# A change to a kernel

A Trainium2 kernel in Tile for eight cores. Each change is traced through the code before it is run; then its result is given, and at the end why.

## The inputs

From the reference program:

~~~python
kernel_name = 'mk_conv_seq_d1_conv_nchw512_372756'
_drawn_inputs = setup_float32
def setup_float32(seed: int = 0):
    np.random.seed(seed)
    _w = jnp.asarray
    def _rec_inputs():
        import jax
        import jax.numpy as jnp
        _gk = jax.random.key(0)
        x = 7.22e-05 + 1 * jax.random.normal(jax.random.fold_in(_gk, 1), (16, 512, 32, 32), jnp.float32)
        return x
    x = _rec_inputs()
    def _L0_conv_setup():
        import jax, jax.numpy as jnp
        import numpy as np
        NUM_GROUPS = 32
        EPS = 1e-06
        NUM_HEADS = 8
        def group_norm32(x, gamma, beta):
            b, c, h, w = x.shape
            xf = x.astype(jnp.float32).reshape(b, NUM_GROUPS, -1)
            mean = xf.mean(axis=-1, keepdims=True)
            var = xf.var(axis=-1, keepdims=True)
            xn = ((xf - mean) * jax.lax.rsqrt(var + EPS)).reshape(b, c, h, w)
            xn = xn * gamma[None, :, None, None] + beta[None, :, None, None]
            return xn.astype(x.dtype)
        key = jax.random.key(0)
        ks = jax.random.split(key, 4)
        b, c, h, w = (16, 512, 32, 32)
        x = jax.random.normal(ks[0], (b, c, h, w), dtype=jnp.float32)
        w_qkv = jax.random.normal(ks[1], (3 * c, c), dtype=jnp.float32) * (1.0 / np.sqrt(c))
        b_qkv = jnp.zeros((3 * c,), dtype=jnp.float32)
        w_proj = jax.random.normal(ks[2], (c, c), dtype=jnp.float32) * (1.0 / np.sqrt(c))
        b_proj = jnp.zeros((c,), dtype=jnp.float32)
        gamma = jnp.ones((c,), dtype=jnp.float32)
        beta = jnp.zeros((c,), dtype=jnp.float32)
        return {'x': x, 'w_qkv': w_qkv, 'b_qkv': b_qkv, 'w_proj': w_proj, 'b_proj': b_proj, 'gamma': gamma, 'beta': beta}
    _L0_conv_all = _L0_conv_setup()
    _L0_conv_in = {k: v for k, v in _L0_conv_all.items() if k in ('w_qkv', 'b_qkv', 'w_proj', 'b_proj', 'gamma', 'beta', )}
    del _L0_conv_all
    return {
        "x": x,
        "L0_conv_w_qkv": _L0_conv_in["w_qkv"],
        "L0_conv_b_qkv": _L0_conv_in["b_qkv"],
        "L0_conv_w_proj": _L0_conv_in["w_proj"],
        "L0_conv_b_proj": _L0_conv_in["b_proj"],
        "L0_conv_gamma": _L0_conv_in["gamma"],
        "L0_conv_beta": _L0_conv_in["beta"],
    }
def setup_float32(seed=0):
    import zlib
    import numpy as np
    out = dict(_drawn_inputs(seed))
    spreads = {'L0_conv_b_qkv': (0.0, 0.1),
     'L0_conv_b_proj': (0.0, 0.1),
     'L0_conv_gamma': (1.0, 0.2),
     'L0_conv_beta': (0.0, 0.1)}
    factors = {}
    for name, (base, spread) in spreads.items():
        noise = np.random.default_rng([zlib.crc32(name.encode()), seed]).standard_normal(out[name].shape)
        drawn = base * np.exp(spread * noise) if base else spread * noise
        out[name] = jnp.asarray(drawn.astype(out[name].dtype))
    for name, factor in factors.items():
        out[name] = (out[name] * factor).astype(out[name].dtype)
    return out
def setup_inputs():
    return {k: jnp.asarray(v).astype(jnp.bfloat16) for k, v in setup_float32(0).items()}
~~~

## The kernel

This version passes the check below.

~~~python
import concourse.bass as bass
import concourse.tile as tile
from concourse import mybir
from concourse.masks import make_identity
from concourse.libnrt import PhysicalAddress
from concourse.kernels.custom_comms.operand import get_peer_info
BF = mybir.dt.bfloat16
F32 = mybir.dt.float32
ACT = mybir.ActivationFunctionType
OP = mybir.AluOpType
ET = mybir.EngineType
L2P = {PhysicalAddress.from_phys(p).to_logical(): PhysicalAddress.from_phys(p) for p in range(128)}
NB = 2
NT = 4
HW = 1024
SCALE = 0.125
EPS = 1e-6
SLICES = {0: [(0, 512), (512, 512)], 1: [(0, 512), (512, 256), (768, 128), (896, 128)]}
def input_shard_spec():
    return {"x": (("core_a", "core_b", "hbm"), None, None, None)}
class Step:
    __slots__ = ("b", "si", "n0", "ns", "pair", "ms", "unit")
class Unit:
    __slots__ = ("b", "si", "n0", "ns", "pair", "steps", "idx", "ptiles")
def build_units():
    units = []
    for b in range(NB):
        combos = []
        for si, (n0, ns) in enumerate(SLICES[b]):
            for pair in range(4):
                combos.append((si, n0, ns, pair))
        for si, n0, ns, pair in combos:
            u = Unit()
            u.b, u.si, u.n0, u.ns, u.pair, u.idx = b, si, n0, ns, pair, len(units)
            u.steps = []
            u.ptiles = {}
            units.append(u)
    steps = []
    for u in units:
        per = 512 // u.ns
        for m0 in range(0, 8, per):
            s = Step()
            s.b, s.si, s.n0, s.ns, s.pair, s.unit = u.b, u.si, u.n0, u.ns, u.pair, u
            s.ms = list(range(m0, m0 + per))
            u.steps.append(len(steps))
            steps.append(s)
    return units, steps
def kernel(tc, ins, outs):
    nc = tc.nc
    out = outs[0]
    x, wqkv, bqkv = ins["x"], ins["L0_conv_w_qkv"], ins["L0_conv_b_qkv"]
    wproj, bproj = ins["L0_conv_w_proj"], ins["L0_conv_b_proj"]
    gamma, beta = ins["L0_conv_gamma"], ins["L0_conv_beta"]
    units, steps = build_units()
    pieces = [(b, si, n0, ns) for b in range(NB) for si, (n0, ns) in enumerate(SLICES[b])]
    land = {}
    for b, si, n0, ns in pieces:
        land[b, si] = nc.dram_tensor(f"land_{b}_{si}", [8, 128, NT * ns], BF)
    from contextlib import ExitStack
    with ExitStack() as st:
        def pool(name, bufs=1, **kw):
            return st.enter_context(tc.tile_pool(name=name, bufs=bufs, **kw))
        const = pool("const")
        psS = pool("psS", 2, space=bass.MemoryType.PSUM)
        psA = pool("psA", 1, space=bass.MemoryType.PSUM)
        psM = pool("psM", 2, space=bass.MemoryType.PSUM)
        ppool = pool("ppool", 34)
        work = pool("work", 2)
        opool = pool("opool", 3)
        xs = [const.tile([128, NT, HW], BF, name=f"x{b}") for b in range(NB)]
        xn = [const.tile([128, NT, HW], BF, name=f"xn{b}") for b in range(NB)]
        wT = const.tile([128, NT, 1536], BF, name="wT")
        wpT = const.tile([128, NT, 512], BF, name="wpT")
        qk = [[const.tile([128, 2, HW], BF, name=f"qk{b}_{p}") for p in range(4)] for b in range(NB)]
        vv = [[const.tile([128, 8, 65], BF, name=f"v{b}_{m}") for m in range(8)] for b in range(NB)]
        ident = const.tile([128, 128], BF, name="ident")
        gmat = const.tile([128, 128], F32, name="gmat")
        par = const.tile([24, 128], BF, name="par")
        parT = const.tile([128, 24], F32, name="parT")
        bvb = const.tile([128, 512], BF, name="bvb")
        rzall = const.tile([128, 128], F32, name="rzall")
        def xsrc(b, t):
            return x[b, t * 128:(t + 1) * 128].rearrange("p h w -> p (h w)")
        for t in range(NT):
            nc.sync.dma_start(out=xs[0][:, t], in_=xsrc(0, t))
        nc.gpsimd.dma_start(out=par[0:4], in_=gamma.rearrange("(t p) -> t p", p=128))
        nc.gpsimd.dma_start(out=par[4:8], in_=beta.rearrange("(t p) -> t p", p=128))
        nc.gpsimd.dma_start(out=par[8:12], in_=bproj.rearrange("(t p) -> t p", p=128))
        nc.gpsimd.dma_start(out=par[12:24], in_=bqkv.rearrange("(t p) -> t p", p=128))
        for k in range(NT):
            nc.sync.dma_start(out=wT[:, k, 0:1024], in_=wqkv[0:1024, k * 128:(k + 1) * 128], transpose=True)
        for k in range(NT):
            nc.sync.dma_start(out=wT[:, k, 1024:1536], in_=wqkv[1024:1536, k * 128:(k + 1) * 128], transpose=True)
        for k in range(NT):
            nc.sync.dma_start(out=wpT[:, k, :], in_=wproj[:, k * 128:(k + 1) * 128], transpose=True)
        nc.sync.dma_start(out=bvb[:], in_=bqkv[1024:1536].rearrange("(a n) -> a n", a=1).to_broadcast([128, 512]))
        nc.sync.dma_start(out=xs[1][:], in_=x[1].rearrange("(t p) h w -> p t (h w)", p=128))
        st.enter_context(tc.manual_schedule(engines={ET.PE, ET.DVE, ET.Activation, ET.Pool}))
        make_identity(nc, ident[:])
        nc.gpsimd.memset(gmat[:], 1.0 / 16)
        nc.gpsimd.affine_select(out=gmat[:].rearrange("p (g j) -> p g j", j=16), in_=gmat[:].rearrange("p (g j) -> p g j", j=16),
                                pattern=[[-16, 8], [0, 16]], compare_op=OP.is_ge, fill=0.0, base=0, channel_multiplier=1)
        nc.gpsimd.affine_select(out=gmat[:].rearrange("p (g j) -> p g j", j=16), in_=gmat[:].rearrange("p (g j) -> p g j", j=16),
                                pattern=[[16, 8], [0, 16]], compare_op=OP.is_ge, fill=0.0, base=15, channel_multiplier=-1)
        for b in range(NB):
            for m in range(8):
                nc.gpsimd.memset(vv[b][m][:, :, 64:65], 1.0)
        def mm_tile(shape, dtype, name):
            return psM.tile(shape, dtype, name=name, tag="mm")
        ptp = mm_tile([128, 24], BF, "ptp")
        nc.tensor.transpose(ptp[:], par[:], ident[0:24, 0:24])
        nc.vector.tensor_copy(parT[:], ptp[:])
        gT, bT, bpT, bqT = parT[:, 0:4], parT[:, 4:8], parT[:, 8:12], parT[:, 12:24]
        ab = [None, None]
        st2s = [const.tile([128, NT, 2], F32, name=f"st2_{b}") for b in range(NB)]
        abt = [const.tile([128, 2, NT], F32, name=f"ab{b}") for b in range(NB)]
        def stat_tile(b, t):
            def go():
                if b == 0 and t == 1:
                    junk = work.tile([128, HW], BF, name="junk")
                    nc.scalar.activation(junk[:], xs[b][:, t], ACT.Identity, scale=1.0 / HW, accum_out=st2s[b][:, t, 0:1])
                    nc.scalar.activation(junk[:], xs[b][:, t], ACT.Square, scale=1.0 / 32, accum_out=st2s[b][:, t, 1:2])
                    return
                bs = work.tile([128, 2, 6], F32, name="bs")
                for h in range(2):
                    nc.vector.bn_stats(bs[:, h], xs[b][:, t, h * 512:(h + 1) * 512])
                nc.vector.bn_aggr(st2s[b][:, t], bs[:].rearrange("p a f -> p (a f)"))
                mt = st2s[b][:, t, 0:1]
                nc.vector.scalar_tensor_tensor(st2s[b][:, t, 1:2], mt, mt, st2s[b][:, t, 1:2], op0=OP.mult, op1=OP.add)
            return go
        def stat_fin(b):
            st2 = st2s[b]
            gp = mm_tile([128, NT, 2], F32, "gp")
            nc.tensor.matmul(gp[:].rearrange("p t k -> p (t k)"), gmat[:], st2[:].rearrange("p t k -> p (t k)"), start=True, stop=True)
            gs = work.tile([128, NT, 2], F32, name="gs")
            nc.vector.tensor_copy(gs[:], gp[:])
            var = work.tile([128, NT], F32, name="var")
            nc.vector.tensor_tensor(var[:], gs[:, :, 0], gs[:, :, 0], op=OP.mult)
            nc.vector.tensor_tensor(var[:], gs[:, :, 1], var[:], op=OP.subtract)
            nc.vector.tensor_scalar(var[:], var[:], 0.0, EPS, op0=OP.max, op1=OP.add)
            rstd = work.tile([128, NT], F32, name="rstd")
            ri = rstd[:].bitcast(mybir.dt.int32)
            nc.vector.tensor_scalar(ri, var[:].bitcast(mybir.dt.int32), 1, None, op0=OP.logical_shift_right)
            nc.vector.tensor_scalar(ri, ri, -1, 0x5F3759DF, op0=OP.mult, op1=OP.add)
            tmp = work.tile([128, NT], F32, name="tmp")
            for _ in range(3):
                nc.vector.tensor_tensor(tmp[:], rstd[:], rstd[:], op=OP.mult)
                nc.vector.scalar_tensor_tensor(tmp[:], tmp[:], -0.5, var[:], op0=OP.mult, op1=OP.mult)
                nc.vector.scalar_tensor_tensor(rstd[:], tmp[:], 1.5, rstd[:], op0=OP.add, op1=OP.mult)
            a, bb = abt[b][:, 0], abt[b][:, 1]
            nc.vector.tensor_tensor(a, rstd[:], gT, op=OP.mult)
            nc.vector.tensor_tensor(bb, gs[:, :, 0], a, op=OP.mult)
            nc.vector.tensor_tensor(bb, bT, bb, op=OP.subtract)
        def xnorm(b, t):
            a, bb = abt[b][:, 0], abt[b][:, 1]
            if b == 0 and t == 1:
                nc.scalar.activation(xn[b][:, t], xs[b][:, t], ACT.Identity, bias=bb[:, t:t + 1], scale=a[:, t:t + 1])
            elif b == 0:
                nc.vector.tensor_scalar(xn[b][:, t], xs[b][:, t], a[:, t:t + 1], bb[:, t:t + 1], op0=OP.mult, op1=OP.add)
            else:
                nc.gpsimd.tensor_scalar(xn[b][:, t], xs[b][:, t], a[:, t:t + 1], bb[:, t:t + 1], op0=OP.mult, op1=OP.add)
        for t in range(NT):
            stat_tile(0, t)()
        stat_fin(0)
        for t in (0, 2, 3, 1):
            xnorm(0, t)
        KORD = (0, 2, 3, 1)
        def f_qk(b, pair, which, half):
            def go():
                ps = mm_tile([128, 512], F32, "qkps")
                ot = which * 4 + pair
                for k in KORD:
                    nc.tensor.matmul(ps[:], wT[:, k, ot * 128:(ot + 1) * 128], xn[b][:, k, half * 512:(half + 1) * 512],
                                     start=(k == KORD[0]), stop=(k == KORD[-1]))
                nc.vector.tensor_scalar(qk[b][pair][:, which, half * 512:(half + 1) * 512], ps[:], bqT[:, ot:ot + 1], None, op0=OP.add)
            return go
        def f_v(b, m):
            def go():
                ps = mm_tile([128, 512], F32, "vps")
                for k in range(NT):
                    nc.tensor.matmul(ps[:], xn[b][:, k, m * 128:(m + 1) * 128], wT[:, k, 1024:1536],
                                     start=(k == 0), stop=(k == NT - 1))
                nc.vector.tensor_tensor(vv[b][m][:, :, 0:64], ps[:].rearrange("p (h d) -> p h d", d=64),
                                        bvb[:].rearrange("p (h d) -> p h d", d=64), op=OP.add)
            return go
        o_tiles = {}
        oT_tiles = {}
        avs = {}
        zoff = [0]
        avbank = psA.tile([128, 2, 512], F32, name="avbank")
        slot = [0]
        def f_av(u, e, j):
            nt = u.ns // 128
            grp = min(2, nt)
            def go():
                jj = j % grp
                av = avbank[:, :, slot[0] * 130:(slot[0] + 1) * 130]
                for m in range(8):
                    pt, off = u.ptiles[m]
                    for r in range(2):
                        nc.tensor.matmul(av[:, r, jj * 65:(jj + 1) * 65], pt[64 * r:64 * r + 64, e, off + j * 128: off + (j + 1) * 128],
                                         vv[u.b][m][64 * r:64 * r + 64, u.pair * 2 + e, :], start=(m == 0), stop=(m == 7))
                if jj == grp - 1:
                    slot[0] = (slot[0] + 1) % 3
                    z0 = zoff[0]
                    zoff[0] += grp
                    rz = rzall[:, z0:z0 + grp]
                    os = work.tile([128, grp, 65], F32, name="os", tag="os")
                    osf = os[:].rearrange("p n d -> p (n d)")
                    nc.vector.tensor_copy(osf, av[:, 0, 0:grp * 65])
                    nc.vector.tensor_tensor(osf, osf, av[:, 1, 0:grp * 65], op=OP.add)
                    nc.vector.reciprocal(rz, os[:, :, 64])
                    if u.idx not in o_tiles:
                        o_tiles[u.idx] = opool.tile([128, nt, 128], BF, name="o", tag="o")
                    nc.vector.tensor_tensor(o_tiles[u.idx][:, j + 1 - grp:j + 1, e * 64:(e + 1) * 64], os[:, :, 0:64],
                                            rz.rearrange("p (n a) -> p n a", a=1).to_broadcast([128, grp, 64]), op=OP.mult)
            return go
        def f_tr(u):
            nt = u.ns // 128
            def go():
                key = (u.b, u.si)
                if key not in oT_tiles:
                    oT_tiles[key] = opool.tile([128, 4, u.ns], BF, name=f"oT{u.ns}", tag="oT")
                tp = mm_tile([128, u.ns], BF, "trps")
                for j in range(nt):
                    nc.tensor.transpose(tp[:, j * 128:(j + 1) * 128], o_tiles[u.idx][:, j], ident[:])
                nc.vector.tensor_copy(oT_tiles[key][:, u.pair], tp[:])
            return go
        y_tiles = {}
        def f_proj(b, si, n0, ns, ct):
            def go():
                key = (b, si)
                if ct == 0:
                    y_tiles[key] = opool.tile([128, NT, ns], BF, name=f"y{ns}", tag="y")
                ps = mm_tile([128, ns], F32, "pjps")
                for k in range(NT):
                    nc.tensor.matmul(ps[:], wpT[:, k, ct * 128:(ct + 1) * 128], oT_tiles[key][:, k], start=(k == 0), stop=(k == NT - 1))
                nc.vector.scalar_tensor_tensor(y_tiles[key][:, ct], ps[:], bpT[:, ct:ct + 1], xs[b][:, ct, n0:n0 + ns], op0=OP.add, op1=OP.add)
                if ct == NT - 1:
                    send(b, si, n0, ns)
            return go
        piece_no = {(b, si): i for i, (b, si, _, _) in enumerate(pieces)}
        cc = st.enter_context(tc.collective(replica_groups=[list(range(8))], shared_outs=[l[:] for l in land.values()], sems=len(pieces)))
        first = [True]
        def send(b, si, n0, ns):
            recv = cc.sems[piece_no[b, si]]
            y = y_tiles[b, si]
            ld = land[b, si]
            for arm in tc.SwitchCoreId(engines=[ET.Pool, ET.SP], n=128):
                r = arm.logical % 8
                base = arm.logical - r
                if r != 0:
                    pi = get_peer_info(arm.pa, L2P[base])
                    cc.remote_dma(ld[r], y[:].rearrange("p t n -> p (t n)"), remote_sem=recv, pid=pi.peer_pid,
                                  routing_id=pi.peer_routing_id, dma_engine_mask=pi.peer_dma_mask)
                else:
                    if first[0]:
                        cc.wait_entry_barrier(synchronizes=[])
                    tot = sum(bin(get_peer_info(L2P[base + q], arm.pa).peer_dma_mask).count("1") for q in range(1, 8))
                    nc.sync.dma_start(out=out[b].rearrange("(t p) h w -> p t (h w)", p=128)[:, :, n0:n0 + ns], in_=y[:])
                    cc.wait_inc(recv, tot, acquire=[ld[:]])
                    for q in range(1, 8):
                        nc.sync.dma_start(out=out[q * 2 + b].rearrange("(t p) h w -> p t (h w)", p=128)[:, :, n0:n0 + ns],
                                          in_=ld[q].rearrange("p (t n) -> p t n", t=NT))
            first[0] = False
        MM = 0.263
        fill = []
        avq = []
        other = {}
        nsteps = len(steps)
        first_unit = {}
        for u in units:
            first_unit.setdefault((u.b, u.pair), u.steps[0])
        bstart = {0: 0, 1: min(u.steps[0] for u in units if u.b == 1)}
        vdone = [0, 0]
        def add(rel, dl, cost, fn):
            fill.append([rel, dl, len(fill), cost, fn])
        def v_item(b, m):
            def go():
                f_v(b, m)()
                vdone[b] += 1
            return go
        B1REL = 30
        for b in range(NB):
            for pair in range(4):
                if b == 0 and pair == 0:
                    continue
                dl = first_unit[b, pair] - 2
                for half in range(2):
                    for which in (1, 0):
                        late = 8 if (b == 0 and half == 1 and which == 0) else 0
                        add(0 if b == 0 else B1REL, dl + late - (0 if late else 3 - (half * 2 + 1 - which)), 4 * MM, f_qk(b, pair, which, half))
            for m in range(8):
                add(0 if b == 0 else B1REL, bstart[b] + 10 + m, 4 * MM, v_item(b, m))
        lastu = {}
        for u in units:
            lastu[u.b, u.si] = u
            end = u.steps[-1] + 1
            nt = u.ns // 128
            n = len(u.steps)
            for e in range(2):
                for j in range(nt):
                    i = len(avq)
                    avq.append((end, i + max(n, min(24, int((nsteps - i) * 0.5))), u, f_av(u, e, j), e == 1 and j == nt - 1))
        for t in range(NT):
            other.setdefault(12 + 3 * t, []).append(stat_tile(1, t))
        other.setdefault(24, []).append(lambda: stat_fin(1))
        for t in range(NT):
            other.setdefault(25, []).append(lambda t=t: xnorm(1, t))
        S = {}
        def emit_qk(s):
            stp = steps[s]
            t = psS.tile([128, 2, 512], F32, name="s", tag="s")
            S[s] = t
            for i, m in enumerate(stp.ms):
                for e in range(2):
                    q = qk[stp.b][stp.pair]
                    nc.tensor.matmul(t[:, e, i * stp.ns:(i + 1) * stp.ns], q[64 * e:64 * e + 64, 1, m * 128:(m + 1) * 128],
                                     q[64 * e:64 * e + 64, 0, stp.n0:stp.n0 + stp.ns], start=True, stop=True)
        def emit_exp(s):
            stp = steps[s]
            p = ppool.tile([128, 2, 512], BF, name="p", tag="p")
            nc.scalar.activation(p[:], S[s][:], ACT.Exp, scale=SCALE)
            for i, m in enumerate(stp.ms):
                stp.unit.ptiles[m] = (p, i * stp.ns)
        PAV, PQK, SW = 0.27, 0.27, 0.22
        future = [16 * 4 * MM * 1.0 + 4.3]
        def emit_av(s):
            _, _, u, fn, last = avq.pop(0)
            fn()
            if last:
                c = u.ns // 128 * 0.066
                future[0] -= c
                add(s, s + 3, c, f_tr(u))
                if lastu[u.b, u.si] is u:
                    for ct in range(4):
                        c = 4 * MM * u.ns / 512
                        future[0] -= c
                        add(s + 2, s + 5 + 2 * ct * u.ns // 512, c, f_proj(u.b, u.si, u.n0, u.ns, ct))
        def avail_av(s):
            return avq and avq[0][0] <= s and vdone[avq[0][2].b] == 8
        for half in range(2):
            for which in (1, 0):
                f_qk(0, 0, which, half)()
        emit_qk(0)
        budget = 0.0
        for s in range(nsteps):
            if s + 1 < nsteps:
                emit_qk(s + 1)
            emit_exp(s)
            left = nsteps - s
            rem = left * PQK + len(avq) * PAV + sum(f[3] for f in fill) * 1.1 + max(0.0, future[0]) * 1.1
            budget += rem / left - PQK
            for fn in other.pop(s, []):
                fn()
            nav = 0
            grouped = False
            while True:
                cand = [f for f in fill if f[0] <= s]
                f = min(cand, key=lambda f: (f[1], f[2])) if cand else None
                a = avq[0] if avail_av(s) and nav < 2 else None
                if a is not None and (f is None or a[1] < f[1] or (nav == 0 and not grouped and f[1] > s)):
                    if a[1] > s and budget < PAV / 2:
                        break
                    emit_av(s)
                    nav += 1
                    budget -= PAV
                elif f is not None:
                    if f[1] > s and budget < (f[3] * 2 if not grouped else f[3]) * 0.6:
                        break
                    if not grouped:
                        budget -= SW
                    grouped = True
                    fill.remove(f)
                    f[4]()
                    budget -= f[3]
                else:
                    break
        while avq:
            emit_av(nsteps)
        for f in sorted(fill, key=lambda f: (f[1], f[2])):
            f[4]()
~~~

## The check

Each version is built for the chip and then run in the instruction-level simulator with its race detector on. The run must end, and the outputs must be finite and agree with the reference within bounds. A version can fail by a data race, a semaphore race, a deadlock, NaN or inf, wrong values, a read of memory that it has not written, or a refusal by the build. The simulator fills memory that was never written with NaN and refuses most reads of bytes that still belong to an earlier tile. Tile gives a tile its slot at its first write; tiles of one tag take their slots in the order in which the code first writes them, while other ready work may be reordered; a deadlock over slots is found when the kernel is built.

## Change 1, to the kernel above

~~~diff
--- before.py
+++ after.py
@@ -187,33 +187,28 @@
         oT_tiles = {}
         avs = {}
         zoff = [0]
-        avbank = psA.tile([128, 2, 512], F32, name="avbank")
-        slot = [0]
-        def f_av(u, e, j):
+        def f_av(u, j):
             nt = u.ns // 128
-            grp = min(2, nt)
-            def go():
-                jj = j % grp
-                av = avbank[:, :, slot[0] * 130:(slot[0] + 1) * 130]
-                for m in range(8):
-                    pt, off = u.ptiles[m]
-                    for r in range(2):
-                        nc.tensor.matmul(av[:, r, jj * 65:(jj + 1) * 65], pt[64 * r:64 * r + 64, e, off + j * 128: off + (j + 1) * 128],
-                                         vv[u.b][m][64 * r:64 * r + 64, u.pair * 2 + e, :], start=(m == 0), stop=(m == 7))
-                if jj == grp - 1:
-                    slot[0] = (slot[0] + 1) % 3
+            def go():
+                if j == 0:
+                    avs[u.idx] = psA.tile([128, 2, 512], F32, name="av", tag="av")
+                av = avs[u.idx]
+                for ph in range(2):
+                    for m in range(8):
+                        pt, off = u.ptiles[m]
+                        for e in range(2):
+                            r = 64 * (e ^ ph)
+                            nc.tensor.matmul(av[:, e, j * 65:(j + 1) * 65], pt[r:r + 64, e, off + j * 128: off + (j + 1) * 128],
+                                             vv[u.b][m][r:r + 64, u.pair * 2 + e, :], start=(ph == 0 and m == 0), stop=(ph == 1 and m == 7))
+                if j == nt - 1:
                     z0 = zoff[0]
-                    zoff[0] += grp
-                    rz = rzall[:, z0:z0 + grp]
-                    os = work.tile([128, grp, 65], F32, name="os", tag="os")
-                    osf = os[:].rearrange("p n d -> p (n d)")
-                    nc.vector.tensor_copy(osf, av[:, 0, 0:grp * 65])
-                    nc.vector.tensor_tensor(osf, osf, av[:, 1, 0:grp * 65], op=OP.add)
-                    nc.vector.reciprocal(rz, os[:, :, 64])
-                    if u.idx not in o_tiles:
-                        o_tiles[u.idx] = opool.tile([128, nt, 128], BF, name="o", tag="o")
-                    nc.vector.tensor_tensor(o_tiles[u.idx][:, j + 1 - grp:j + 1, e * 64:(e + 1) * 64], os[:, :, 0:64],
-                                            rz.rearrange("p (n a) -> p n a", a=1).to_broadcast([128, grp, 64]), op=OP.mult)
+                    zoff[0] += 2 * nt
+                    rz = rzall[:, z0:z0 + 2 * nt].rearrange("p (e n a) -> p e n a", e=2, a=1)
+                    avv = av[:, :, 0:nt * 65].rearrange("p e (n d) -> p e n d", d=65)
+                    nc.vector.reciprocal(rz, avv[:, :, :, 64:65])
+                    o_tiles[u.idx] = opool.tile([128, nt, 128], BF, name="o", tag="o")
+                    nc.vector.tensor_tensor(o_tiles[u.idx][:].rearrange("p n (e d) -> p e n d", e=2), avv[:, :, :, 0:64],
+                                            rz.to_broadcast([128, 2, nt, 64]), op=OP.mult)
             return go
         def f_tr(u):
             nt = u.ns // 128
@@ -298,10 +293,9 @@
             end = u.steps[-1] + 1
             nt = u.ns // 128
             n = len(u.steps)
-            for e in range(2):
-                for j in range(nt):
-                    i = len(avq)
-                    avq.append((end, i + max(n, min(24, int((nsteps - i) * 0.5))), u, f_av(u, e, j), e == 1 and j == nt - 1))
+            for j in range(nt):
+                i = 2 * len(avq) + 1
+                avq.append((end, i + max(n, min(24, int((nsteps - i) * 0.5))), u, f_av(u, j), j == nt - 1))
         for t in range(NT):
             other.setdefault(12 + 3 * t, []).append(stat_tile(1, t))
         other.setdefault(24, []).append(lambda: stat_fin(1))
@@ -323,7 +317,7 @@
             nc.scalar.activation(p[:], S[s][:], ACT.Exp, scale=SCALE)
             for i, m in enumerate(stp.ms):
                 stp.unit.ptiles[m] = (p, i * stp.ns)
-        PAV, PQK, SW = 0.27, 0.27, 0.22
+        PAV, PQK, SW = 0.54, 0.27, 0.22
         future = [16 * 4 * MM * 1.0 + 4.3]
         def emit_av(s):
             _, _, u, fn, last = avq.pop(0)
@@ -354,26 +348,23 @@
             for fn in other.pop(s, []):
                 fn()
             nav = 0
-            grouped = False
+            grouped = 0.0
             while True:
                 cand = [f for f in fill if f[0] <= s]
                 f = min(cand, key=lambda f: (f[1], f[2])) if cand else None
-                a = avq[0] if avail_av(s) and nav < 2 else None
-                if a is not None and (f is None or a[1] < f[1] or (nav == 0 and not grouped and f[1] > s)):
-                    if a[1] > s and budget < PAV / 2:
-                        break
+                a = avq[0] if avail_av(s) and nav < 1 else None
+                if f is not None and (f[1] <= s or (grouped and (grouped < 1.5 or f[3] < 0.5))
+                                      or (budget >= 1.2 and not (a and a[1] <= f[1]))):
+                    if not grouped:
+                        budget -= SW
+                    grouped += f[3]
+                    fill.remove(f)
+                    f[4]()
+                    budget -= f[3]
+                elif a is not None and (a[1] <= s or budget >= PAV / 2):
                     emit_av(s)
                     nav += 1
                     budget -= PAV
-                elif f is not None:
-                    if f[1] > s and budget < (f[3] * 2 if not grouped else f[3]) * 0.6:
-                        break
-                    if not grouped:
-                        budget -= SW
-                    grouped = True
-                    fill.remove(f)
-                    f[4]()
-                    budget -= f[3]
                 else:
                     break
         while avq:
~~~

### Trace

1. The hunks in order.
 - `f_av`: `avbank` (`psA`, three 130-column slots) becomes a per-unit tile `av`, tag "av", `psA` with one buffer. The bank index changes from row half `r` to head `e`. `os` goes; `rz`, `o_tiles` and the division now run once per unit.
 - `avq`: one entry per `j`, not per `(e, j)`; `i = 2 * len(avq) + 1`.
 - `PAV` doubles.
 - The main loop: new selection rule for fills, at most one AV item per step.

2. PSUM space. `av` is 2*512*4 = 4 KiB, two banks. `psS` takes 2 x 2 banks and `psM` 2 x 1, so the sum is 8 of 8, as before. Column use is at most 4*65 = 260 of 512 per bank.

3. Slot of `av`. Is one buffer a deadlock? All j of one unit are contiguous in `avq`, and the last `go` issues both DVE readers before the next unit's first matmul. The release therefore depends only on earlier instructions. The wait is finite.

4. Bits. `start=(ph == 0 and m == 0)` clears the whole bank's bits for each j. For j=1 the group j=0 in the same bank is already finished, with 16 matmuls issued, and only bits are cleared. Groups e=0 and e=1 are open together but in different banks. Sums are kept.

5. Row tiles. Operands start at partition `r = 64 * (e ^ ph)`, so the row tile is r. The first trip: ph=0, m=0 gives e=0 rows 0-63 into bank 0, and e=1 rows 64-127 into bank 1. Throughout phase 0 each bank has one row tile. The phase boundary gives, in issue order:
 - ph0 m7 e0: rows 0-63, bank 0
 - ph0 m7 e1: rows 64-127, bank 1
 - ph1 m0 e0: rows 64-127, bank 0
 - ph1 m0 e1: rows 0-63, bank 1

 Bank 0 thus receives the first from one row tile and the third from the other, at the same columns `j*65:(j+1)*65`, all 128 partitions. Bank 1 likewise has the second and fourth. The removed code had `av[:, r, ...]`: one bank per row tile, always.

6. Does anything order those writes? The Trainium skill's PSUM page states that different row tiles may not access the same bank at the same time, that the ISA cannot restrict it, and that software must synchronize; overlapping writes give error 1004 or silently wrong sums. No other engine's instruction and no semaphore wait lies between the phases. Tile gives two TensorE instructions queue order only, which it documents as insufficient across row tiles; the advice there is one PSUM tile per row tile, which `av` breaks.

7. Is there an accidental order? The TensorE page reports matmuls starting and ending in program order. The third matmul shares its row tile with the second, so it should begin streaming after the second has streamed, and the second ends no earlier than the first. That would leave little or no real overlap, and the `e ^ ph` interleave appears to rely on it. It is a timing argument, not a synchronization: the first and third share no row group, and no wait joins them. A detector that treats row tiles as unordered will report it; one that models in-order completion may not.

8. The same pattern at the end of a `go`: ph1 m7 e0 (rows 64-127, bank 0) against the next j's ph0 m0 e0 (rows 0-63, bank 0). Other matmuls, such as `emit_qk`, usually sit between since `nav < 1`, but the phase boundary inside each of the 64 items has none.

9. DVE shapes. `avv` is [128, 2, nt, 65]; reciprocal takes [128, 2, nt, 1] into `rz` of the same shape. The multiply reads one PSUM tensor and one SBUF tensor, with three free dims each, output [128, 2, nt, 64] into SBUF. One PSUM input is legal. `(e d)` with e=2 gives d=64, so head e lands at columns 64e, the old layout.

10. `rzall` columns. Batch 0: 8 units x 8 = 64. Batch 1: 4*(8+4+2+2) = 64. The last slice ends at 128 exactly.

11. P tiles. Unit k in batch 0 owns items 4k..4k+3; the last has i = 8k+7 and deadline at most 8k+31. Live tiles then run from 8k to 8k+31, 32 of 34. Deadlines are two steps apart at first and never coincide near the end (120, 121, 122, 123, 124, 125, 127), so one item a step suffices.

12. `o` slots and the tail. `f_tr` has deadline s+3 and is now emitted whenever `f[1] <= s`, ahead of the AV item. With one-item units at s, s+1, s+2, the first transpose precedes the fourth `o`. Item 63 has end 128 and is left for `while avq`. Items 61 and 62 may still await transposes at that point; item 60, due by 124, has had its own by 127. Three slots hold three tiles.

13. Fills. Pair 1 of batch 0 has deadlines 3, 4, 5 and a late 14; `emit_qk(8)` comes at s=7, after them, and the late half is first needed in slice 1. `v` of batch 0 is due by 17. `f_proj` stays after `f_tr`: deadlines s+5 onward against s+3. No read precedes its writer.

14. Weighing. Space, slots, shapes, bits and deadlines close. What remains is step 5: two row tiles accumulating into one bank with no synchronization at every phase boundary, on every schedule. The saving possibility is step 7's in-order streaming being credited by the detector. The forecast is a PSUM bank conflict between row tiles, reported as a data race at the first AV item.

Verdict before the run: it fails with a data race (chance of passing: 33 in 100).

### Result

The version failed with a data race.

~~~text
concourse.bass_interp.WorkerRaceCondition: Worker process crashed during simulation: 1 (exit code 1), 2 (exit code 1), 3 (exit code 1), 4 (exit code 1), 5 (exit code 1), 6 (exit code 1), 7 (exit code 1), 8 (exit code 1)
Worker 1 raised bass_rust.PsumBankConflict: PSUM bank conflict (core 0): PE WRITE(av_579) and the earlier PE WRITE(av_579) both use PSUM bank 4, partitions 0-31, and nothing orders them: the earlier instruction is PE instruction #334 and engine PE is only synchronized with PE instructions through #295. PSUM collision: two Tensor Engine matmuls from different row tiles (stationary operands at SBUF partitions 0 and 64, tiling mode 64x128) write the same PSUM bank quadrant (partitions 0-127 and 0-127) without ordering. The PE array runs different row tiles of one tiling mode concurrently; on trn2 [cut]
Prior Instruction I-594 :  PE Matmult wait:S[Pool_88]>=13 out=[dt.float32@av_579_set:[[1024, 128], [1, 65]]] in=[dt.bfloat16@v0_7_136_set:[[520, 64], [1, 65]], dt.bfloat16@p_355_set:[[1024, 64], [1, 128]]] start_tensor_calc=False stop_tensor_calc=False tile_size=(64, 128) tile_position=(0, 0) ldweights=False  layer=timed_kernel
Current Instruction I-596 :  PE Matmult out=[dt.float32@av_579_set:[[1024, 128], [1, 65]]] in=[dt.bfloat16@v0_0_129_set+33280:[[520, 64], [1, 65]], dt.bfloat16@p_284_set+65536:[[1024, 64], [1, 128]]] start_tensor_calc=False stop_tensor_calc=False tile_size=(64, 128) tile_position=(64, 0) ldweights=False  layer=timed_kernel
Prior Instruction Traceback:
File "kernel.py", line 365, in kernel
emit_av(s)
File "kernel.py", line 324, in emit_av
fn()
File "kernel.py", line 201, in go
nc.tensor.matmul(av[:, e, j * 65:(j + 1) * 65], pt[r:r + 64, e, off + j * 128: off + (j + 1) * 128],
~~~

## Trying a fix

Step 5 found it: prior I-594 (PE #334, `v0_7`, tile_position (0, 0)) is its first write and current I-596 (`v0_0`, (64, 0)) its third, both in bank 4; PE is synchronized only through #295. Contracting all 128 rows per matmul leaves one row tile, also curing step 8.

~~~diff
--- before.py
+++ after.py
@@ -194,11 +194,9 @@
                     avs[u.idx] = psA.tile([128, 2, 512], F32, name="av", tag="av")
                 av = avs[u.idx]
-                for ph in range(2):
-                    for m in range(8):
-                        pt, off = u.ptiles[m]
-                        for e in range(2):
-                            r = 64 * (e ^ ph)
-                            nc.tensor.matmul(av[:, e, j * 65:(j + 1) * 65], pt[r:r + 64, e, off + j * 128: off + (j + 1) * 128],
-                                             vv[u.b][m][r:r + 64, u.pair * 2 + e, :], start=(ph == 0 and m == 0), stop=(ph == 1 and m == 7))
+                for m in range(8):
+                    pt, off = u.ptiles[m]
+                    for e in range(2):
+                        nc.tensor.matmul(av[:, e, j * 65:(j + 1) * 65], pt[:, e, off + j * 128: off + (j + 1) * 128],
+                                         vv[u.b][m][:, u.pair * 2 + e, :], start=(m == 0), stop=(m == 7))
                 if j == nt - 1:
                     z0 = zoff[0]
~~~

Each head's bank now receives eight full-height matmuls per `j`, covering the same 1024 keys, and no row tile can meet another there. PSUM stays at 8 banks, and `start` clears only bits of finished columns in its bank. The remaining risk is a fault hidden behind the first: the new drain order against three `o` slots, or the four-dimensional reads of `av`. Recounting both finds nothing, so a pass is likely. Chance of passing: 88 in 100.

The patched version passed the check.

The pass confirms that full-height matmuls remove the conflict and that space, slots and reads hold; the patched version was not run on a chip. The patch cures the fault: in the banks of `av` no row-tile switch is left inside an item or between items. It keeps the per-unit `av`, the bank per head and the single division, and gives up the `e ^ ph` pairing of two row tiles, with 16 matmuls per item instead of 32. `emit_qk` already keeps one row tile per bank.

## Why change 1 failed

The rule, in the message and in the Trainium skill's PSUM page, is that different row tiles of one tiling mode may not access one bank quadrant at the same time and that software must order them. The removed code obeyed it through `av[:, r, ...]`: one row tile per bank.

For this pair, with one matmul between and the skill's in-order starts and completions, harm is unclear (not run).

The trace in hindsight. Steps 5 and 6 decided it, and both hold. The first result settles step 7's doubt for the detector, which does not credit issue order between row tiles of one tiling mode in one bank quadrant; for a chip it stays open. Step 8's second boundary, between items `j` and `j+1`, is likely a conflict too but not named by the message. Recounted and borne out by the pass: 8 of 8 banks; 64 + 64 = 128 `rzall` columns; 64 items; deadlines 120 to 125 and 127, then 129 for item 63. The patched version keeps step 3's single-buffer `psA`.

To carry over. When a change moves K=64 row-tiled matmuls to another PSUM index, list for each bank quadrant which stationary start partitions write it, and at each switch look for a real wait between the two matmuls rather than queue order. Where both halves only sum into one output, one K=128 matmul removes the switch.
